# A change to a kernel

A Trainium2 kernel in raw Bass. Each change is traced through the code before it is run; then its result is given, and at the end why.

## The kernel

This version passes the check below. Parts that the changes do not touch are left out, as marked.

~~~python
# ... lines 1 to 7 stand in the diff
    H, T = x.shape[0] // B, x.shape[1]
    KH = H // P
    ITEMS = 2
    PT = ITEMS * T
    IC = KH * T
    PAIRS = B // ITEMS
    CHUNKS = shared.shape[0] // P
    CW = shared.shape[1]
    QUARTERS = experts.shape[0] // (E * P)
    QC = CHUNKS // QUARTERS
    QW = QC * CW
    ROUTED = ITEMS * 2 * QUARTERS
    PER_S = ROUTED // CHUNKS
    STEPS = CHUNKS + ROUTED
    LORA_SCALE = 32.0 / 16.0
    MIX = 1.0 / 12.0
    GATE, UP, DOWN = 0, H, 2 * H
    BIAS_AT, MIX_AT, LOGITS_AT = 0, KH, KH + B
    A_AT = LOGITS_AT + B * E
    B_AT = A_AT + H
    assert small.shape == (P, B_AT + H) and PT == 512 and QC * T == PT and CW == 3 * H
    LAG = 2
    HB = 3
    RAW = 4
    SPLIT = 4
# ... lines 33 to 39 stand in the diff
            return LEAD + r
        return (PER_S + 1) * (r // PER_S) + 1 + r % PER_S
    def earlier(it):
        return not isinstance(it, int) or it >= 1
    KINDS = []
    for j in range(CHUNKS):
# ... lines 46 to 60 stand in the diff
    ctx = ExitStack()
    with ctx:
        def sb(name, shape, dt=F32):
            return ctx.enter_context(nc.sbuf_tensor(name, shape, dt))
        def sem(name):
            return ctx.enter_context(nc.semaphore(name))
        x_in = sb("x_in", [P, ITEMS * IC])
        x_hi, x_lo = sb("x_hi", [P, ITEMS * IC], F32R), sb("x_lo", [P, ITEMS * IC], F32R)
        small_in = sb("small_in", [P, B_AT + H])
        bias, mix = small_in[:, BIAS_AT:MIX_AT], sb("mix", [P, B])
        a_raw, b_raw = small_in[:, A_AT:B_AT], small_in[:, B_AT:B_AT + H]
        a_hi, a_lo = sb("a_hi", [P, H], F32R), sb("a_lo", [P, H], F32R)
        mixed_b_hi, mixed_b_lo = sb("mixed_b_hi", [P, 2 * H], F32R), sb("mixed_b_lo", [P, 2 * H], F32R)
        base = sb("base", [P, KH * H])
        w0 = sb("w0", [P, 2, KH * H])
        mixed_b = w0[:, 0, :]
        w0_hi, w0_lo = sb("w0_hi", [P, 2, KH * H], F32R), sb("w0_lo", [P, 2, KH * H], F32R)
# ... lines 78 to 83 stand in the diff
        top = sb("top", [P, B, TOP])
        top_e = sb("top_e", [P, B, TOP], U32)
        share, share_mix, route_w = (sb(n, [P, B, 2]) for n in ("share", "share_mix", "route_w"))
        idle = sb("idle", [P, T], BF16)
        s_raw = sb("s_raw", [P, CW])
        s_hi, s_lo = sb("s_hi", [P, CHUNKS, CW], F32R), sb("s_lo", [P, CHUNKS, CW], F32R)
        w_raw = sb("w_raw", [P, RAW, QW])
# ... lines 91 to 96 stand in the diff
            return ctx.enter_context(nc.psum_tensor(name, [P, PT], F32))
        gate_ps = [bank(f"gate_ps{i}") for i in range(2)]
# ... lines 99 to 110 stand in the diff
        routing = sem("routing")
        shifted_exp = sem("shifted_exp")
        top_done = sem("top_done")
# ... lines 114 to 119 stand in the diff
        lora_ready = sem("lora_ready")
        w0_done, w0_hi_done, w0_lo_done = sem("w0_done"), sem("w0_hi_done"), sem("w0_lo_done")
        l0_ready = sem("l0_ready")
        x1_done, x1_hi_done, x1_lo_done = sem("x1_done"), sem("x1_hi_done"), sem("x1_lo_done")
        s_hi_done, s_lo_done = sem("s_hi_done"), sem("s_lo_done")
        w_hi_done, w_lo_done = sem("w_hi_done"), sem("w_lo_done")
        gate_ready, up_ready, gelu_done = sem("gate_ready"), sem("up_ready"), sem("gelu_done")
        hid_done, hid_hi_done, hid_lo_done = sem("hid_done"), sem("hid_hi_done"), sem("hid_lo_done")
        down_done = sem("down_done")
        out_ready = sem("out_ready")
        y_done = sem("y_done")
        y_stored = [sem(f"y_stored{m}") for m in range(KH)]
        x_v = x.rearrange("(b k p) t -> p (b k) t", p=P, k=KH)
        outT_v = outT.rearrange("(k p) t -> p k t", p=P)
        def parity(it):
            return it % 2 if isinstance(it, int) else it & 1
        def x1_item(tile, it, i):
            return tile[:, cols(parity(it) * (ITEMS * IC) + i * IC, IC)]
        def x1_chunk(tile, it, i, k):
            return tile[:, cols(parity(it) * (ITEMS * IC) + i * IC + k * T, T)]
        def x1_pair(tile, it, k):
            v = tile[:].rearrange("p (n t) -> p n t", t=T)
            start = parity(it) * (ITEMS * KH) + k
            if isinstance(start, int):
                return v[:, start:start + (ITEMS - 1) * KH + 1:KH, :]
            return v[:, bass.DynSlice(start, ITEMS, KH), :]
        def cols(start, n):
            return slice(start, start + n) if isinstance(start, int) else bass.ds(start, n)
        def s_landing(j):
            return w_raw[:, RAW - 1, (j - 1) * CW:j * CW] if 1 <= j < LEAD else s_raw[:]
        block = ctx.enter_context(nc.Block())
        @block.sync
        def _(sp):
            numbers = top_e[:].rearrange("p b n -> p (b n)")
            def load_x(it):
                sp.wait_ge(x1_done, it * ITEMS)
                sp.dma_start(x_in[:].rearrange("p (n t) -> p n t", t=T),
                             x_v[:, cols(it * (ITEMS * KH), ITEMS * KH), :]).then_inc(x_loaded, 16)
            def load_shared(j):
                if j < LEAD:
                    sp.dma_start(s_landing(j), shared[j * P:(j + 1) * P, :]).then_inc(lead_s_loaded[j], 16)
# ... lines 161 to 166 stand in the diff
                    sp.dma_start(outT_v[:, m, cols(it * PT, PT)], y[:, m, :]).then_inc(y_stored[m], 16)
            def load_pair(it, first=False, last=False):
                for r in range(ROUTED):
                    if r == RAW + AHEAD and not first:
                        store_y(it - 1)
                    if r == RAW and not last:
                        load_x(it + 1)
                    item, choice = r // (2 * QUARTERS), r // QUARTERS % 2
                    if r % QUARTERS == 0:
                        if first:
                            sp.wait_ge(chosen, ITEMS if r == 0 else B)
                        e = sp.value_load(numbers[0:1, cols(it * (ITEMS * TOP) + item * TOP + choice, 1)],
                                          min_val=0, max_val=E - 1)
                        row = sp.snap(e * (QUARTERS * P))
                    if first and r == RAW - 1:
                        sp.wait_ge(s_lo_done, LEAD)
                    if not first or r >= RAW:
                        sp.wait_ge(w_lo_done, it * ROUTED + (r - RAW + 1))
                    sp.dma_start(w_raw[:, r % RAW, :], experts[bass.ds(row + (r % QUARTERS) * P, P), :]) \
# ... lines 186 to 197 stand in the diff
            with sp.Fori(1, PAIRS - 1) as it:
                load_pair(it)
            load_pair(PAIRS - 1, last=True)
            store_y(PAIRS - 1)
            for m in range(KH):
                sp.wait_ge(y_stored[m], 16 * PAIRS)
        @block.gpsimd
# ... lines 205 to 222 stand in the diff
            def x_part(it, i):
                if earlier(it):
                    act.wait_ge(x_loaded, 16 * it)
                    act.wait_ge(l0_ready, it * ITEMS)
                else:
                    act.wait_ge(first_x_loaded[i], 16)
# ... lines 229 to 237 stand in the diff
                nc.scalar.activation(x1_item(x1_hi, it, i), x1_item(x1, it, i), ACT.Copy).then_inc(x1_hi_done, 1)
            def shared_part(j):
                if j < LEAD:
                    act.wait_ge(lead_s_loaded[j], 16)
# ... lines 242 to 247 stand in the diff
                    act.wait_ge(down_done, it * STEPS + (step_of(r - SPLIT, first=not earlier(it)) + 1))
                elif not known_free:
                    act.wait_ge(down_done, it * STEPS + (step_of(r - SPLIT + ROUTED) + 1 - STEPS))
                nc.scalar.activation(w_hi[:, r % SPLIT, :], w_raw[:, r % RAW, :], ACT.Copy).then_inc(w_hi_done, 1)
            def pair(it, first=False, last=False):
                for s, (is_shared, n) in enumerate(kinds_of(it)):
                    act.wait_ge(gate_ready, it * STEPS + (s + 1))
                    if not first or s >= 2:
                        act.wait_ge(hid_done, it * STEPS + (s - 1))
                    nc.scalar.activation(gelu[:, s % 2, :], gate_ps[s % 2][:], ACT.Gelu_apprx_tanh) \
                      .then_inc(gelu_done, 1)
                    if first and (is_shared or n + AHEAD < ROUTED):
                        for shared_one, one in parts_made_at(s):
                            if shared_one:
                                shared_part(one)
                            else:
                                quarter_part(0, one, known_free=True)
                    elif is_shared:
                        pass
                    elif n + AHEAD < ROUTED:
                        quarter_part(it, n + AHEAD)
                    elif not last:
                        quarter_part(it + 1, n + AHEAD - ROUTED)
                    act.wait_ge(hid_done, it * STEPS + (s + 1))
# ... lines 272 to 277 stand in the diff
                                mixed_b_part(it + 1, i)
                                x_part(it + 1, i)
                            if s == W_STEP + i:
                                w0_part(it + 1, i)
                            if s == X1_STEP + i:
# ... lines 283 to 303 stand in the diff
            pair(PAIRS - 1, last=True)
        @block.vector
        def _(dve):
            route_n = [0]
            def link(ins):
                route_n[0] += 1
                ins.then_inc(routing, 1)
                dve.wait_ge(routing, route_n[0])
            def over_e(t):
                return t[:].broadcast_to([P, B, E])
            def route_shift():
                link(nc.vector.tensor_reduce(top_logit[:], logits, AX.X, ALU.max))
                link(nc.vector.tensor_tensor(shifted[:], logits, over_e(top_logit), ALU.subtract))
            def softmax():
                dve.wait_ge(shifted_exp, 1)
                link(nc.vector.tensor_reduce(total[:], shifted[:], AX.X, ALU.add))
                link(nc.vector.reciprocal(total[:], total[:]))
                link(nc.vector.tensor_tensor(prob[:], shifted[:], over_e(total), ALU.mult))
            def choose(items):
                for b in items:
                    nc.vector.max(top[:, b, :], prob[:, b, :]).then_inc(top_done, 1)
                for b in items:
                    dve.wait_ge(top_done, b + 1)
                    nc.vector.max_index(top_e[:, b, :], top[:, b, :], prob[:, b, :]).then_inc(chosen, 1)
            def weigh():
                link(nc.vector.tensor_tensor(both[:], top[:, :, 0:1], top[:, :, 1:2], ALU.add))
                link(nc.vector.reciprocal(both[:], both[:]))
                link(nc.vector.tensor_tensor(share[:], top[:, :, 0:2], both[:].broadcast_to([P, B, 2]), ALU.mult))
                link(nc.vector.tensor_scalar(share_mix[:], share[:], 1.0 - MIX, None, ALU.mult))
                link(nc.vector.scalar_tensor_tensor(route_w[:], share[:], MIX, share_mix[:], ALU.mult, ALU.add))
            weight_of = route_w[:].rearrange("p b n -> p (b n)")
            def lo_part(out, value, hi):
                return nc.vector.tensor_tensor(out, value, hi.bitcast(F32), ALU.subtract)
            def x_part(it, i):
                dve.wait_ge(x_hi_done, it * ITEMS + (i + 1))
# ... lines 339 to 350 stand in the diff
            def w0_make(it, i):
                dve.wait_ge(lora_ready, it * ITEMS + (i + 1))
                nc.vector.tensor_tensor(w0[:, i, :], l0_ps[i][:], base[:], ALU.add).then_inc(w0_done, 1)
            def w0_part(it, i):
                dve.wait_ge(w0_hi_done, it * ITEMS + (i + 1))
                lo_part(w0_lo[:, i, :], w0[:, i, :], w0_hi[:, i, :]).then_inc(w0_lo_done, 1)
            def x1_make(it, i):
                dve.wait_ge(l0_ready, it * ITEMS + (i + 1))
                for m in range(KH):
                    ins = nc.vector.scalar_tensor_tensor(
                        x1_chunk(x1, it, i, m), l0_ps[i][:, m * T:(m + 1) * T], bias[:, m:m + 1],
                        x_in[:, i * IC + m * T:i * IC + (m + 1) * T], ALU.add, ALU.add)
                ins.then_inc(x1_done, 1)
            def x1_part(it, i):
                dve.wait_ge(x1_hi_done, it * ITEMS + (i + 1))
                lo_part(x1_item(x1_lo, it, i), x1_item(x1, it, i), x1_item(x1_hi, it, i)).then_inc(x1_lo_done, 1)
# ... lines 367 to 372 stand in the diff
            def residual(it, m):
                if m < KH - 1:
                    dve.wait_ge(out_ready, it * (KH - 1) + (m + 1))
                else:
                    dve.wait_ge(down_done, it * STEPS + STEPS)
                if earlier(it):
                    dve.wait_ge(y_stored[m], 16 * it)
                nc.vector.tensor_tensor(y[:, m, :].rearrange("p (i t) -> p i t", t=T),
                                        out_ps[m][:].rearrange("p (i t) -> p i t", t=T), x1_pair(x1, it, m),
                                        ALU.add).then_inc(y_done, 1)
            def pair(it, first=False, last=False):
                for s, (is_shared, n) in enumerate(kinds_of(it)):
                    dve.wait_ge(gelu_done, it * STEPS + (s + 1))
                    dve.wait_ge(up_ready, it * STEPS + (s + 1))
                    if not first or s >= 2:
                        dve.wait_ge(hid_lo_done, it * STEPS + (s - 1))
                    if is_shared:
                        ins = nc.vector.tensor_tensor(hid[:, s % 2, :], gelu[:, s % 2, :], up_ps[s % 2][:], ALU.mult)
                    else:
                        w = weight_of[:, cols(it * 4 + n // QUARTERS, 1)]
                        ins = nc.vector.scalar_tensor_tensor(hid[:, s % 2, :], gelu[:, s % 2, :], w, up_ps[s % 2][:],
                                                             ALU.mult, ALU.mult)
                    ins.then_inc(hid_done, 1)
                    if s == LAG - 1 and not first:
                        for m in range(KH):
                            residual(it - 1, m)
                    if first and (is_shared or n + AHEAD < ROUTED):
                        for shared_one, one in parts_made_at(s):
                            if shared_one:
                                shared_part(one)
                            else:
                                quarter_part(0, one)
                    elif is_shared:
                        pass
                    elif n + AHEAD < ROUTED:
                        quarter_part(it, n + AHEAD)
                    elif not last:
# ... lines 410 to 415 stand in the diff
                                mixed_b_make(it + 1, i)
                                mixed_b_part(it + 1, i)
                                x_part(it + 1, i)
                            if s == W_STEP + i:
                                w0_make(it + 1, i)
                                w0_part(it + 1, i)
# ... lines 422 to 452 stand in the diff
            pair(PAIRS - 1, last=True)
            for m in range(KH):
                residual(PAIRS - 1, m)
        @block.tensor
        def _(pe):
            def product(out, w, x, start, stop):
                (wh, wl), (xh, xl) = w, x
                nc.tensor.matmul(out, wl, xh, start=start, stop=False)
                nc.tensor.matmul(out, wh, xl, start=False, stop=False)
                return nc.tensor.matmul(out, wh, xh, start=False, stop=stop)
            def lora(it):
                if earlier(it):
                    pe.wait_ge(x1_done, it * ITEMS)
                for i in range(ITEMS):
                    pe.wait_ge(mixed_b_hi_done, it * ITEMS + (i + 1))
                    pe.wait_ge(mixed_b_lo_done, it * ITEMS + (i + 1))
                    b = slice(i * H, (i + 1) * H)
                    for k in range(KH):
                        a = slice(k * P, (k + 1) * P)
# ... lines 472 to 477 stand in the diff
                    pe.wait_ge(x_lo_done, it * ITEMS + (i + 1))
                    pe.wait_ge(w0_hi_done, it * ITEMS + (i + 1))
                    pe.wait_ge(w0_lo_done, it * ITEMS + (i + 1))
                    for m in range(KH):
                        for k in range(KH):
                            w = slice(k * H + m * P, k * H + (m + 1) * P)
                            c = slice(i * IC + k * T, i * IC + (k + 1) * T)
                            ins = product(l0_ps[i][:, m * T:(m + 1) * T], (w0_hi[:, i, w], w0_lo[:, i, w]),
                                          (x_hi[:, c], x_lo[:, c]), k == 0, k == KH - 1)
                    ins.then_inc(l0_ready, 1)
            def step_products(it, s):
                is_shared, n = kinds_of(it)[s]
                if is_shared:
                    return s_hi[:, n, :], s_lo[:, n, :], [
                        (0, slice(0, PT), lambda k: (x1_pair(x1_hi, it, k), x1_pair(x1_lo, it, k)))]
                i = n // (2 * QUARTERS)
                return w_hi[:, n % SPLIT, :], w_lo[:, n % SPLIT, :], [
                    (c * CW, slice(c * T, (c + 1) * T),
                     lambda k: (x1_chunk(x1_hi, it, i, k), x1_chunk(x1_lo, it, i, k))) for c in range(QC)]
            def gate_up(it, s, first):
                is_shared, n = kinds_of(it)[s]
                if s == 0:
                    pe.wait_ge(x1_hi_done, it * ITEMS + ITEMS)
                    pe.wait_ge(x1_lo_done, it * ITEMS + ITEMS)
# ... lines 502 to 504 left out
                elif first:
                    pe.wait_ge(s_hi_done, n + 1)
                    pe.wait_ge(s_lo_done, n + 1)
                hi, lo, groups = step_products(it, s)
                for ps, which, ready, free in ((gate_ps, GATE, gate_ready, gelu_done), (up_ps, UP, up_ready, hid_done)):
                    if not first or s >= 2:
                        pe.wait_ge(free, it * STEPS + (s - 1))
                    for at, out, x in groups:
                        for k in range(KH):
                            w = slice(at + which + k * P, at + which + (k + 1) * P)
                            ins = product(ps[s % 2][:, out], (hi[:, w], lo[:, w]), x(k), k == 0, k == KH - 1)
                    ins.then_inc(ready, 1)
            def first_gate_up():
# ... lines 518 to 523 stand in the diff
                        for k in range(KH):
                            w = slice(which + k * P, which + (k + 1) * P)
                            ins = product(ps[0][:, i * T:(i + 1) * T], (s_hi[:, 0, w], s_lo[:, 0, w]),
                                          (x1_chunk(x1_hi, 0, i, k), x1_chunk(x1_lo, 0, i, k)), k == 0, k == KH - 1)
                        if i == ITEMS - 1:
                            ins.then_inc(ready, 1)
            def down(it, s):
                is_shared, n = kinds_of(it)[s]
                pe.wait_ge(hid_hi_done, it * STEPS + (s + 1))
                pe.wait_ge(hid_lo_done, it * STEPS + (s + 1))
                if is_shared:
                    hi, lo, parts, width, at = s_hi[:, n, :], s_lo[:, n, :], 1, PT, 0
# ... lines 536 to 541 stand in the diff
                    for c in range(parts):
                        w = slice(c * CW + DOWN + m * P, c * CW + DOWN + (m + 1) * P)
                        h = slice(c * width, (c + 1) * width)
                        ins = product(out_ps[m][:, at:at + width], (hi[:, w], lo[:, w]),
                                      (hid_hi[:, s % HB, h], hid_lo[:, s % HB, h]), s == 0,
                                      s == STEPS - 1 and c == parts - 1)
                    if m == KH - 1:
                        ins.then_inc(down_done, 1)
                    elif s == STEPS - 1:
                        ins.then_inc(out_ready, 1)
            def pair(it, first=False, last=False):
                for s in range(STEPS):
                    if first and s == 0:
                        first_gate_up()
                    else:
                        gate_up(it, s, first)
                    if s >= LAG:
                        down(it, s - LAG)
                    elif not first:
# ... lines 561 to 578 stand in the diff
                down(PAIRS - 1, s)
def kernel(**inputs):
    import numpy as np
    import concourse.bacc as bacc
    from concourse.bass_utils import run_bass_kernel_spmd
    P = 128
    a = {k: np.asarray(v) for k, v in inputs.items()}
    B, T, H = a["x"].shape
    E, R, C = a["L0_cond_As"].shape
    I = a["L1_cond_shared_gate"].shape[1]
    K, CH, QUARTERS = H // P, I // P, 4
    def chunks(gate, up, down):
        n = gate.shape[0]
        g, u = (w.reshape(n, K, P, CH, P).transpose(0, 3, 2, 1, 4).reshape(n, CH, P, K * P) for w in (gate, up))
        return np.concatenate([g, u, down.reshape(n, CH, P, H)], axis=3)
    w = chunks(a["L1_cond_skill_gate"], a["L1_cond_skill_up"], a["L1_cond_skill_down"])
    QC = CH // QUARTERS
    w = w.reshape(E, QUARTERS, QC, P, 3 * H).transpose(0, 1, 3, 2, 4).reshape(E * QUARTERS * P, QC * 3 * H)
# ... lines 597 to 602 stand in the diff
            np.tile(a["cond_8"].reshape(1, B * E), (P, 1)),
            a["L0_cond_As"].reshape(E * R, C),
            a["L0_cond_Bs"].transpose(0, 2, 1).reshape(E * R, H),
        ], axis=1),
        "base_wT": a["L0_cond_W_base"].T,
        "experts": w,
        "shared": s,
    }
    arrays = {k: np.ascontiguousarray(v) for k, v in arrays.items()}
    nc = bacc.Bacc("TRN2", target_bir_lowering=False, num_devices=1)
    args = [nc.dram_tensor(k, v.shape, mybir.dt.from_np(v.dtype), kind="ExternalInput").ap()
            for k, v in arrays.items()]
    out = nc.dram_tensor("outT", (H, B * T), mybir.dt.float32, kind="ExternalOutput").ap()
    cond_resid_kernel(nc, *args, out, B, E)
    r = run_bass_kernel_spmd(nc, [arrays], core_ids=[0])
    return np.ascontiguousarray(r.results[0]["outT"].T).reshape(B, T, H)
~~~

## The check

Each version is built for the chip and then run in the instruction-level simulator with its race detector on. The run must end, and the outputs must be finite and agree with the reference within bounds. A version can fail by a data race, a semaphore race, a deadlock, NaN or inf, wrong values, a read of memory that it has not written, or a refusal by the build. The simulator fills memory that was never written with NaN and refuses most reads of bytes that still belong to an earlier tile.

## Change 1, to the kernel above

~~~diff
--- before.py
+++ after.py
@@ -1,7 +1,7 @@
 from contextlib import ExitStack
 import concourse.bass as bass
 from concourse import mybir
-def cond_resid_kernel(nc, x, small, base_wT, experts, shared, outT, B, E):
+def cond_resid_kernel(nc, x, a_T, small, base_wT, experts, shared, outT, B, E):
     F32, F32R, BF16, U32 = mybir.dt.float32, mybir.dt.float32r, mybir.dt.bfloat16, mybir.dt.uint32
     ALU, ACT, AX = mybir.AluOpType, mybir.ActivationFunctionType, mybir.AxisListType
     P = 128
@@ -33,7 +33,8 @@
     AHEAD = 2
     TOP = 8
     WARM = 18
-    LEAD = 3
+    LEAD = 2
+    A_STEP = 2
     X_STEP, LORA_STEP, W_STEP, L0_STEP, X1_STEP = 3, 6, 8, 11, 13
     def step_of(r, first=False):
         if first and r < LEAD * PER_S:
@@ -46,15 +47,13 @@
         KINDS += [(True, j)] + [(False, j * PER_S + i) for i in range(PER_S)]
     MIXED = LEAD + LEAD * PER_S
     FIRST_KINDS = [(True, j) for j in range(LEAD)] + [(False, r) for r in range(LEAD * PER_S)] + KINDS[MIXED:]
-    assert len(FIRST_KINDS) == STEPS and KINDS[MIXED] == (True, LEAD) and LEAD * CW <= CW + QW
+    assert len(FIRST_KINDS) == STEPS and KINDS[MIXED] == (True, LEAD) and LEAD - 1 <= QC
     def kinds_of(it):
         return FIRST_KINDS if isinstance(it, int) and it == 0 else KINDS
     def parts_made_at(s):
         is_shared, n = FIRST_KINDS[s]
-        if s == 0:
-            return [(True, 1), (True, 2)]
         if s < LEAD:
-            return [(False, s - 1)]
+            return [(False, s)]
         if is_shared:
             return [(True, n + 1)] if n + 1 < CHUNKS else []
         return [(False, n + AHEAD)] + ([(True, LEAD)] if n == LEAD else [])
@@ -78,6 +77,12 @@
         x1 = sb("x1", [P, 2 * ITEMS * IC])
         x1_hi, x1_lo = sb("x1_hi", [P, 2 * ITEMS * IC], F32R), sb("x1_lo", [P, 2 * ITEMS * IC], F32R)
         table = sb("table", [P, 4])
+        aT_raw = w0[:, 1, 0:H]
+        base_hi, base_lo = w0_hi[:, 0, :], w0_lo[:, 0, :]
+        b_hi, b_lo = w0_hi[:, 1, 0:H], w0_lo[:, 1, 0:H]
+        aT_hi, aT_lo = w0_hi[:, 1, H:2 * H], w0_lo[:, 1, H:2 * H]
+        h_hi, h_lo = mixed_b_hi, mixed_b_lo
+        ident = x1_hi[:, ITEMS * IC:ITEMS * IC + P]
         logits = small_in[:, LOGITS_AT:A_AT].rearrange("p (b e) -> p b e", e=E)
         shifted, prob = sb("shifted", [P, B, E]), sb("prob", [P, B, E])
         top_logit, total, both = (sb(n, [P, B, 1]) for n in ("top_logit", "total", "both"))
@@ -91,6 +96,7 @@
         w_hi, w_lo = sb("w_hi", [P, SPLIT, QW], F32R), sb("w_lo", [P, SPLIT, QW], F32R)
         gelu = sb("gelu", [P, 2, PT])
         hid = sb("hid", [P, 2, PT])
+        sb("hid_offset", [P, 48])
         hid_hi, hid_lo = sb("hid_hi", [P, HB, PT], F32R), sb("hid_lo", [P, HB, PT], F32R)
         y = sb("y", [P, KH, PT])
         def bank(name):
@@ -99,12 +105,16 @@
         up_ps = [bank(f"up_ps{i}") for i in range(2)]
         out_ps = [bank(f"out_ps{m}") for m in range(KH)]
         l0_ps = [bank(f"l0_ps{i}") for i in range(ITEMS)]
+        h_ps = [gate_ps[1][:, 0:T], up_ps[1][:, 0:T]]
+        first_x1_ps = [[l0_ps[i][:, 0:T], out_ps[i][:, 0:T]] for i in range(ITEMS)]
         small_loaded = sem("small_loaded")
         base_loaded = sem("base_loaded")
         first_x_loaded = [sem(f"first_x_loaded{i}") for i in range(ITEMS)]
         x_loaded = sem("x_loaded")
+        aT_loaded = sem("aT_loaded")
         lead_s_loaded = [sem(f"lead_s_loaded{j}") for j in range(LEAD)]
         s_loaded = sem("s_loaded")
+        ident_set = sem("ident_set")
         w_loaded = [sem(f"w_loaded{i}") for i in range(RAW)]
         idle_set = sem("idle_set")
         table_set = sem("table_set")
@@ -114,6 +124,10 @@
         chosen = sem("chosen")
         mix_scaled = sem("mix_scaled")
         a_hi_done, a_lo_done = sem("a_hi_done"), sem("a_lo_done")
+        aT_hi_done, aT_lo_done = sem("aT_hi_done"), sem("aT_lo_done")
+        b_hi_done, b_lo_done = sem("b_hi_done"), sem("b_lo_done")
+        first_half_ready = sem("first_half_ready")
+        first_half_hi_done, first_half_lo_done = sem("first_half_hi_done"), sem("first_half_lo_done")
         x_hi_done, x_lo_done = sem("x_hi_done"), sem("x_lo_done")
         mixed_b_done = sem("mixed_b_done")
         mixed_b_hi_done, mixed_b_lo_done = sem("mixed_b_hi_done"), sem("mixed_b_lo_done")
@@ -161,6 +175,9 @@
                 else:
                     sp.wait_ge(s_lo_done, 1 if j == LEAD else j)
                     sp.dma_start(s_landing(j), shared[j * P:(j + 1) * P, :]).then_inc(s_loaded, 16)
+            def load_first_x(i):
+                sp.dma_start(x_in[:, i * IC:(i + 1) * IC].rearrange("p (k t) -> p k t", t=T),
+                             x_v[:, i * KH:(i + 1) * KH, :]).then_inc(first_x_loaded[i], 16)
             def store_y(it):
                 for m in range(KH):
                     sp.wait_ge(y_done, it * KH + (m + 1))
@@ -186,12 +203,13 @@
                       .then_inc(w_loaded[r % RAW], 16)
                     if first and r % PER_S == PER_S - 1 and LEAD <= 1 + r // PER_S < CHUNKS:
                         load_shared(1 + r // PER_S)
+            load_first_x(0)
+            sp.dma_start(aT_raw.rearrange("p (k n) -> p k n", k=KH), a_T.rearrange("(k p) n -> p k n", p=P)) \
+              .then_inc(aT_loaded, 16)
             sp.dma_start(small_in[:], small).then_inc(small_loaded, 16)
-            for i in range(ITEMS):
-                sp.dma_start(x_in[:, i * IC:(i + 1) * IC].rearrange("p (k t) -> p k t", t=T),
-                             x_v[:, i * KH:(i + 1) * KH, :]).then_inc(first_x_loaded[i], 16)
             sp.dma_start(base[:].rearrange("p (k n) -> p k n", k=KH), base_wT.rearrange("(k p) n -> p k n", p=P)) \
               .then_inc(base_loaded, 16)
+            load_first_x(1)
             for j in range(LEAD):
                 load_shared(j)
             load_pair(0, first=True)
@@ -205,18 +223,15 @@
         def _(pool):
             nc.gpsimd.memset(table[:], 0.0).then_inc(table_set, 1)
             nc.gpsimd.memset(idle[:], 0.0).then_inc(idle_set, 1)
-            for i in range(ITEMS):
-                pool.wait_ge(x_hi_done, i + 1)
-                c = slice(i * IC, (i + 1) * IC)
-                nc.gpsimd.tensor_tensor(x_lo[:, c], x_in[:, c], x_hi[:, c].bitcast(F32), ALU.subtract) \
-                  .then_inc(x_lo_done, 1)
-            pool.wait_ge(s_hi_done, 1)
-            nc.gpsimd.tensor_tensor(s_lo[:, 0, :], s_raw[:], s_hi[:, 0, :].bitcast(F32), ALU.subtract) \
-              .then_inc(s_lo_done, 1)
+            pool.wait_ge(idle_set, 1)
+            nc.gpsimd.affine_select(ident, idle[:, 0:P], [[1, P]], ALU.not_equal, 1.0, base=0, channel_multiplier=-1) \
+              .then_inc(ident_set, 1)
         @block.scalar
         def _(act):
             def mixed_b_part(it, i):
-                if earlier(it):
+                if isinstance(it, int) and it == 1:
+                    act.wait_ge(l0_ready, ITEMS)
+                else:
                     act.wait_ge(lora_ready, it * ITEMS)
                 nc.scalar.activation(mixed_b_hi[:, i * H:(i + 1) * H], b_raw, ACT.Copy,
                                      scale=mix[:, cols(it * ITEMS + i, 1)]).then_inc(mixed_b_hi_done, 1)
@@ -229,9 +244,8 @@
                 nc.scalar.activation(x_hi[:, i * IC:(i + 1) * IC], x_in[:, i * IC:(i + 1) * IC], ACT.Copy) \
                   .then_inc(x_hi_done, 1)
             def w0_part(it, i):
-                act.wait_ge(w0_done, it * ITEMS + (i + 1))
-                if earlier(it):
-                    act.wait_ge(l0_ready, it * ITEMS)
+                act.wait_ge(w0_done, it * ITEMS + (i + 1 - ITEMS))
+                act.wait_ge(l0_ready, it * ITEMS)
                 nc.scalar.activation(w0_hi[:, i, :], w0[:, i, :], ACT.Copy).then_inc(w0_hi_done, 1)
             def x1_part(it, i):
                 act.wait_ge(x1_done, it * ITEMS + (i + 1))
@@ -242,6 +256,20 @@
                 else:
                     act.wait_ge(s_loaded, 16 * (j - LEAD + 1))
                 nc.scalar.activation(s_hi[:, j, :], s_landing(j), ACT.Copy).then_inc(s_hi_done, 1)
+            def first_h_part(i):
+                act.wait_ge(lora_ready, i + 1)
+                nc.scalar.activation(h_hi[:, i * H:(i + 1) * H], h_ps[i], ACT.Copy, scale=mix[:, i:i + 1]) \
+                  .then_inc(mixed_b_hi_done, 1)
+            def first_x1_part(i, m):
+                act.wait_ge(*((l0_ready, i + 1) if m else (first_half_ready, i + 1)))
+                nc.scalar.activation(x1_chunk(x1_hi, 0, i, m), first_x1_ps[i][m], ACT.Identity, bias=bias[:, m:m + 1]) \
+                  .then_inc(x1_hi_done if m else first_half_hi_done, 1)
+            def first_x1_make(i):
+                for m in range(KH):
+                    act.wait_ge(*((x1_lo_done, i + 1) if m else (first_half_lo_done, i + 1)))
+                    ins = nc.scalar.activation(x1_chunk(x1, 0, i, m), first_x1_ps[i][m], ACT.Identity,
+                                               bias=bias[:, m:m + 1])
+                ins.then_inc(x1_done, 1)
             def quarter_part(it, r, known_free=False):
                 act.wait_ge(w_loaded[r % RAW], it * (16 * ROUTED // RAW) + 16 * (r // RAW + 1))
                 if r >= SPLIT:
@@ -272,6 +300,8 @@
                     if not first or s >= HB:
                         act.wait_ge(down_done, it * STEPS + (s - HB + 1))
                     nc.scalar.activation(hid_hi[:, s % HB, :], hid[:, s % 2, :], ACT.Copy).then_inc(hid_hi_done, 1)
+                    if first and s == A_STEP:
+                        nc.scalar.activation(a_hi[:], a_raw, ACT.Copy).then_inc(a_hi_done, 1)
                     if not last:
                         for i in range(ITEMS):
                             if s == X_STEP + i:
@@ -283,21 +313,28 @@
                                 x1_part(it + 1, i)
             act.wait_ge(table_set, 1)
             nc.scalar.activation(table[:, 0:1], table[:, 1:2], ACT.Exp)
+            x_part(0, 0)
+            act.wait_ge(aT_loaded, 16)
+            nc.scalar.activation(aT_hi, aT_raw, ACT.Copy).then_inc(aT_hi_done, 1)
             act.wait_ge(small_loaded, 16)
-            nc.scalar.activation(a_hi[:], a_raw, ACT.Copy).then_inc(a_hi_done, 1)
-            act.wait_ge(mix_scaled, 1)
-            for i in range(ITEMS):
-                mixed_b_part(0, i)
-            x_part(0, 0)
+            nc.scalar.activation(b_hi, b_raw, ACT.Copy).then_inc(b_hi_done, 1)
+            act.wait_ge(base_loaded, 16)
+            nc.scalar.activation(base_hi, base[:], ACT.Copy).then_inc(w0_hi_done, ITEMS)
             act.wait_ge(routing, 2)
             nc.scalar.activation(shifted[:], shifted[:], ACT.Exp).then_inc(shifted_exp, 1)
+            act.wait_ge(mix_scaled, 1)
+            first_h_part(0)
             x_part(0, 1)
-            for i in range(ITEMS):
-                w0_part(0, i)
+            for m in range(KH):
+                first_x1_part(0, m)
+            first_h_part(1)
             shared_part(0)
             nc.scalar.activation(table[:, 2:3], table[:, 3:4], ACT.Gelu_apprx_tanh)
+            for m in range(KH):
+                first_x1_part(1, m)
+            shared_part(1)
             for i in range(ITEMS):
-                x1_part(0, i)
+                first_x1_make(i)
             pair(0, first=True)
             with act.Fori(1, PAIRS - 1) as it:
                 pair(it)
@@ -339,12 +376,11 @@
                 c = slice(i * IC, (i + 1) * IC)
                 lo_part(x_lo[:, c], x_in[:, c], x_hi[:, c]).then_inc(x_lo_done, 1)
             def mixed_b_make(it, i):
-                if earlier(it):
-                    dve.wait_ge(w0_hi_done, it * ITEMS)
+                dve.wait_ge(w0_hi_done, it * ITEMS)
                 nc.vector.tensor_scalar(mixed_b[:, i * H:(i + 1) * H], b_raw, mix[:, cols(it * ITEMS + i, 1)], None,
                                         ALU.mult).then_inc(mixed_b_done, 1)
             def mixed_b_part(it, i):
-                dve.wait_ge(mixed_b_done, it * ITEMS + (i + 1))
+                dve.wait_ge(mixed_b_done, it * ITEMS + (i + 1 - ITEMS))
                 dve.wait_ge(mixed_b_hi_done, it * ITEMS + (i + 1))
                 c = slice(i * H, (i + 1) * H)
                 lo_part(mixed_b_lo[:, c], mixed_b[:, c], mixed_b_hi[:, c]).then_inc(mixed_b_lo_done, 1)
@@ -367,6 +403,16 @@
             def shared_part(j):
                 dve.wait_ge(s_hi_done, j + 1)
                 lo_part(s_lo[:, j, :], s_landing(j), s_hi[:, j, :]).then_inc(s_lo_done, 1)
+            def first_h_part(i):
+                dve.wait_ge(mixed_b_hi_done, i + 1)
+                c = slice(i * H, (i + 1) * H)
+                nc.vector.scalar_tensor_tensor(h_lo[:, c], h_ps[i], mix[:, i:i + 1], h_hi[:, c].bitcast(F32),
+                                               ALU.mult, ALU.subtract).then_inc(mixed_b_lo_done, 1)
+            def first_x1_part(i, m):
+                dve.wait_ge(*((x1_hi_done, i + 1) if m else (first_half_hi_done, i + 1)))
+                nc.vector.scalar_tensor_tensor(x1_chunk(x1_lo, 0, i, m), first_x1_ps[i][m], bias[:, m:m + 1],
+                                               x1_chunk(x1_hi, 0, i, m).bitcast(F32), ALU.add, ALU.subtract) \
+                  .then_inc(x1_lo_done if m else first_half_lo_done, 1)
             def quarter_part(it, r):
                 dve.wait_ge(w_hi_done, it * ROUTED + (r + 1))
                 lo_part(w_lo[:, r % SPLIT, :], w_raw[:, r % RAW, :], w_hi[:, r % SPLIT, :]).then_inc(w_lo_done, 1)
@@ -410,6 +456,12 @@
                         quarter_part(it + 1, n + AHEAD - ROUTED)
                     dve.wait_ge(hid_hi_done, it * STEPS + (s + 1))
                     lo_part(hid_lo[:, s % HB, :], hid[:, s % 2, :], hid_hi[:, s % HB, :]).then_inc(hid_lo_done, 1)
+                    if first and s == 0:
+                        choose(range(ITEMS, B))
+                        weigh()
+                    if first and s == A_STEP:
+                        dve.wait_ge(a_hi_done, 1)
+                        lo_part(a_lo[:], a_raw, a_hi[:]).then_inc(a_lo_done, 1)
                     if not last:
                         for i in range(ITEMS):
                             if s == X_STEP + i:
@@ -422,31 +474,29 @@
                             if s == X1_STEP + i:
                                 x1_make(it + 1, i)
                                 x1_part(it + 1, i)
+            x_part(0, 0)
+            dve.wait_ge(aT_hi_done, 1)
+            lo_part(aT_lo, aT_raw, aT_hi).then_inc(aT_lo_done, 1)
             dve.wait_ge(small_loaded, 16)
             nc.vector.tensor_scalar(mix[:], small_in[:, MIX_AT:LOGITS_AT], LORA_SCALE, None, ALU.mult) \
               .then_inc(mix_scaled, 1)
+            route_shift()
+            dve.wait_ge(w0_hi_done, ITEMS)
+            lo_part(base_lo, base[:], base_hi).then_inc(w0_lo_done, ITEMS)
+            dve.wait_ge(b_hi_done, 1)
+            lo_part(b_lo, b_raw, b_hi).then_inc(b_lo_done, 1)
             dve.wait_ge(mix_scaled, 1)
-            for i in range(ITEMS):
-                mixed_b_make(0, i)
-            dve.wait_ge(a_hi_done, 1)
-            lo_part(a_lo[:], a_raw, a_hi[:]).then_inc(a_lo_done, 1)
-            mixed_b_part(0, 0)
-            route_shift()
-            mixed_b_part(0, 1)
-            dve.wait_ge(base_loaded, 16)
-            dve.wait_ge(mixed_b_lo_done, ITEMS)
-            for i in range(ITEMS):
-                w0_make(0, i)
-            for i in range(ITEMS):
-                w0_part(0, i)
+            first_h_part(0)
             softmax()
+            x_part(0, 1)
             choose(range(ITEMS))
-            x1_make(0, 0)
-            x1_part(0, 0)
-            x1_make(0, 1)
-            x1_part(0, 1)
-            choose(range(ITEMS, B))
-            weigh()
+            for m in range(KH):
+                first_x1_part(0, m)
+            first_h_part(1)
+            shared_part(0)
+            for m in range(KH):
+                first_x1_part(1, m)
+            shared_part(1)
             pair(0, first=True)
             with dve.Fori(1, PAIRS - 1) as it:
                 pair(it)
@@ -472,6 +522,33 @@
                         ins = product(l0_ps[i][:, k * H:(k + 1) * H], (a_hi[:, a], a_lo[:, a]),
                                       (mixed_b_hi[:, b], mixed_b_lo[:, b]), True, True)
                     ins.then_inc(lora_ready, 1)
+            def first_h(i):
+                pe.wait_ge(x_hi_done, i + 1)
+                pe.wait_ge(x_lo_done, i + 1)
+                for k in range(KH):
+                    a, c = slice(k * P, (k + 1) * P), slice(i * IC + k * T, i * IC + (k + 1) * T)
+                    ins = product(h_ps[i], (aT_hi[:, a], aT_lo[:, a]), (x_hi[:, c], x_lo[:, c]), k == 0, k == KH - 1)
+                ins.then_inc(lora_ready, 1)
+            def first_x_and_base(i):
+                for m in range(KH):
+                    c = slice(i * IC + m * T, i * IC + (m + 1) * T)
+                    nc.tensor.matmul(first_x1_ps[i][m], ident, x_lo[:, c], start=True, stop=False)
+                    nc.tensor.matmul(first_x1_ps[i][m], ident, x_hi[:, c], start=False, stop=False)
+                pe.wait_ge(w0_hi_done, ITEMS)
+                pe.wait_ge(w0_lo_done, ITEMS)
+                for m in range(KH):
+                    for k in range(KH):
+                        w = slice(k * H + m * P, k * H + (m + 1) * P)
+                        c = slice(i * IC + k * T, i * IC + (k + 1) * T)
+                        product(first_x1_ps[i][m], (base_hi[:, w], base_lo[:, w]), (x_hi[:, c], x_lo[:, c]), False, False)
+            def first_lora(i):
+                pe.wait_ge(mixed_b_hi_done, i + 1)
+                pe.wait_ge(mixed_b_lo_done, i + 1)
+                h = slice(i * H, (i + 1) * H)
+                for m in range(KH):
+                    w = slice(m * P, (m + 1) * P)
+                    product(first_x1_ps[i][m], (b_hi[:, w], b_lo[:, w]), (h_hi[:, h], h_lo[:, h]), False, True) \
+                        .then_inc(l0_ready if m else first_half_ready, 1)
             def layer0(it):
                 for i in range(ITEMS):
                     pe.wait_ge(x_hi_done, it * ITEMS + (i + 1))
@@ -518,6 +595,8 @@
                 pe.wait_ge(s_hi_done, 1)
                 pe.wait_ge(s_lo_done, 1)
                 for i in range(ITEMS):
+                    pe.wait_ge(first_half_hi_done, i + 1)
+                    pe.wait_ge(first_half_lo_done, i + 1)
                     pe.wait_ge(x1_hi_done, i + 1)
                     pe.wait_ge(x1_lo_done, i + 1)
                     for ps, which, ready in ((gate_ps, GATE, gate_ready), (up_ps, UP, up_ready)):
@@ -536,6 +615,8 @@
                 else:
                     i = n // (2 * QUARTERS)
                     hi, lo, parts, width, at = w_hi[:, n % SPLIT, :], w_lo[:, n % SPLIT, :], QC, T, i * T
+                if s == 0 and not earlier(it):
+                    pe.wait_ge(x1_done, ITEMS)
                 for m in range(KH):
                     if s == 0 and earlier(it):
                         pe.wait_ge(y_done, it * KH + (m + 1 - KH))
@@ -561,18 +642,30 @@
                         down(it - 1, s - LAG + STEPS)
                     if not last:
                         if s == LORA_STEP:
+                            if first:
+                                pe.wait_ge(a_hi_done, 1)
+                                pe.wait_ge(a_lo_done, 1)
                             lora(it + 1)
                         if s == L0_STEP:
                             layer0(it + 1)
+            def keep_busy(n):
+                for _ in range(n):
+                    nc.tensor.matmul(out_ps[0][:, 0:T], idle[:, 0:P], idle[:], start=True, stop=True)
             pe.wait_ge(idle_set, 1)
-            for _ in range(WARM):
-                nc.tensor.matmul(out_ps[0][:, 0:T], idle[:, 0:P], idle[:], start=True, stop=True)
-            pe.wait_ge(a_hi_done, 1)
-            pe.wait_ge(a_lo_done, 1)
-            lora(0)
-            layer0(0)
+            keep_busy(WARM)
+            pe.wait_ge(aT_hi_done, 1)
+            pe.wait_ge(aT_lo_done, 1)
+            first_h(0)
+            pe.wait_ge(ident_set, 1)
+            first_x_and_base(0)
+            pe.wait_ge(b_hi_done, 1)
+            pe.wait_ge(b_lo_done, 1)
+            first_lora(0)
+            first_h(1)
+            first_x_and_base(1)
+            first_lora(1)
             pair(0, first=True)
-            with pe.Fori(1, PAIRS - 1) as it:
+            for it in range(1, PAIRS - 1):
                 pair(it)
             pair(PAIRS - 1, last=True)
             for s in range(STEPS - LAG, STEPS):
@@ -597,6 +690,7 @@
     s = chunks(*(a[f"L1_cond_shared_{n}"][None] for n in ("gate", "up", "down"))).reshape(CH * P, 3 * H)
     arrays = {
         "x": a["x"].transpose(0, 2, 1).reshape(B * H, T),
+        "a_T": a["L0_cond_As"].reshape(E * R, C).T,
         "small": np.concatenate([
             a["L0_cond_b_base"].reshape(K, P).T,
             np.repeat(a["cond_8"].T, R, axis=0),
~~~

### Trace

1. Hunks in order.
- Signature gains `a_T`; `LEAD` 3→2; `A_STEP = 2`; the assert and `parts_made_at` change.
- Aliases: `aT_raw`, `base_hi/lo`, `b_hi/lo`, `aT_hi/lo` in `w0`, `w0_hi`, `w0_lo`; `h_hi/lo` in `mixed_b_hi`, `mixed_b_lo`; `ident` in the parity-1 part of `x1_hi`. A 48-column `hid_offset` is added.
- PSUM aliases: `h_ps` in `gate_ps[1]`, `up_ps[1]`; `first_x1_ps` in `l0_ps[i]`, `out_ps[i]`. New semaphores follow.
- SP: load order, `load_first_x`, the `a_T` load.
- Pool: the lo parts go, `affine_select` writes `ident`.
- ACT and DVE: new first-pair prologue, shifted wait counts, `a_hi`/`a_lo` at step 2, `choose(range(ITEMS, B))` and `weigh()` after step 0.
- PE: `first_h`, `first_x_and_base`, `first_lora`, new waits, and `Fori` becomes a Python `range`.
- Host: `a_T` is added second, matching the signature.

2. Shapes. `lora` writes `l0_ps[i][:, k*H:(k+1)*H]`, and `QC * T == PT`, `PT = 2*T = 512` give T=256, QC=2. With QUARTERS=4, CHUNKS=8, ROUTED=16, PER_S=2, STEPS=24. H=256 and KH=2 fit the 512-column bank and the two-entry `first_x1_ps[i]`. `a_T` is [256,128] and lands as [128,2,128] in the 256 columns of `aT_raw`. The host's blocks at `A_AT`/`B_AT` have E*R=128 rows.

3. Algebra. `first_h` contracts channels, giving A·x on 128 rows; ACT scales by `mix[:, i]`, per row; `first_lora` contracts those rows with `b`. `first_x_and_base` adds x through `ident`, with base. ACT adds bias. The sum equals base·x + B(mix·A x) + x + bias, the same as `x1_make`. The select value is j−p: not equal keeps the 0 of `idle`, equal fills 1.0, so `ident` is an identity. Bank flags: `start=True` only on the first ident product of each bank, and the two m live in different banks, so no group clears another's bits.

4. SBUF total, since it is near the limit. Fixed bytes: x_in and its halves 12288; small without its B terms 2056; a 2048; mixed_b 4096; base 2048; w0 12288; x1 24576; table 16; idle 512; s_raw 3072; s halves 49152; w_raw 24576; w halves 49152; gelu and hid 8192; offset 192; hid halves 12288; y 4096. Sum 210648. The rest is 108·B + 12·B·E. `LORA_SCALE = 32.0 / 16.0` suggests R=16, E=8; B=8 would add 1632, giving 212280, under about 208 KiB. B is not printed; only 192 bytes were added, so just a narrow range of B·E would break it.

5. Prologue order, is there a cycle? ACT: x_hi(0), aT_hi, b_hi, base_hi, exp after `routing` 2, h(0) after `lora_ready` 1, x_hi(1), x1 parts 0, h(1), shared 0, x1 parts 1, shared 1, make. DVE: x_lo(0), aT_lo, mix, two links, base_lo, b_lo, h_lo(0), softmax, x_lo(1), choose, x1_lo 0, h_lo(1), shared 0, x1_lo 1, shared 1. PE: h(0), base(0), lora(0), h(1), base(1), lora(1). h(1) needs `x_lo_done` 2, which DVE reaches after `shifted_exp`, already given by ACT. No wait points forward into a blocked engine. No cycle.

6. PSUM readers. `h_ps[0]` is read by ACT, then by DVE after `mixed_b_hi_done`. `gate_up(0,1)` reuses banks `gate_ps[1]`/`up_ps[1]` with no free wait, as s=1; is that a collision? `first_lora(1)` already waited `mixed_b_hi_done` and `mixed_b_lo_done` at 2, so both readers finished. `first_x1_ps`: ACT hi, DVE after hi, ACT `first_x1_make` after lo, so no two engines share a bank. While ACT reads `l0_ps[0]`, PE may write `out_ps[0]`, another bank. `down(0,0)` writes `out_ps` after `pe.wait_ge(x1_done, ITEMS)`, and `lora(1)` waits the same count. Closed.

7. Aliased SBUF. `w0_part(1,i)` on ACT overwrites base_hi, b_hi, aT_hi after `l0_ready` ≥ 2, raised by the last product of `first_lora(1)`; the Trainium skill says matmuls complete in program order, so all reads are over. DVE's lo halves follow through `w0_hi_done` 3 and 4. `mixed_b_hi` overwrites `h_hi` under `l0_ready, ITEMS`. `aT_raw` is overwritten by `w0_make(1,1)`; DVE earlier waited `aT_hi_done` for ACT's read, and its own read in the `aT_lo` part is covered by the wait for `lora_ready` 4, since PE waited `aT_lo_done` before it raised `lora_ready`. `ident` is overwritten by x1_part(1,0), behind `x1_done` 3, hence `l0_ready` 3, hence PE past its ident products. x_in reload waits `x1_done` 2, which follows all x_in readers through the lo parts.

8. Counts. `w0_hi_done` gets 2 from base_hi, so pair 1 waits 3, 4. `w0_done` and `mixed_b_done` start at 0, and the new `- ITEMS` gives 1, 2 for it=1 and 3, 4 for it=2. `lora_ready` 2, then 3, 4. `x1_hi_done` and `x1_lo_done` rise only for m=1, so 2. `x1_done` now has two producers: ACT for pair 0, DVE later. Could DVE's increments satisfy the wait for 2? `x1_make(1,0)` needs `l0_ready` 3, after PE's wait for 2 in `lora(1)`. Ordered. The two `then_inc(..., ITEMS)` step by 2 on a compute instruction. The Trainium skill gives compute increments as 1, while `then_inc` takes a number and nothing printed refuses 2; this remains a small risk.

9. LEAD=2 schedule. FIRST_KINDS: S0,S1,r0..r3, then KINDS[6]=S2. Made at s=0: r0; s=1: r1; s=2: r2; s=3: r3; s=4: r4 and S2; s=5: r5; s=6: S3; s=7: r6. Each piece precedes its use: r0 at step 2, S2 at step 6. `r4` on ACT waits `down_done` 3, from down(2), which PE issues at s=4 after gate_up(4), whose r2 was made at s=2. SP: r=3 waits `s_lo_done` 2 (the landing of S1 in slot 3), then loads S2 after 1; r=4 waits `x1_done` 2 and `chosen` B, met at DVE step 0, whose quarter r0 needed only `chosen` 2; r=5 then loads S3 after `s_lo_done` 3 at s=4, and r6 is needed at s=7. r=7 loads S4 after S3's lo at s=6, before s=9. No cycle.

10. `weigh()` at step 0 precedes the first `weight_of` read at step 2, and its links wait for each producer. `a_hi`/`a_lo` come at step 2; PE waits for them before `lora(1)` at step 6.

11. Unrolled PE. With it=1, `down(it - 1, 22)` now uses FIRST_KINDS, equal to KINDS beyond entry 6, so steps 22 and 23 agree. `x1_pair` takes its integer branch. `earlier(1)` is true, so `y_done` waits remain. Middle and last pairs give the same counts as the loop.

12. Operands. `h_ps` or `first_x1_ps` is the only PSUM input of each DVE instruction; Pool touches only SBUF; `bias` is loaded under `small_loaded` on ACT and DVE. Residual reads ACT's `x1` behind `down_done` or `out_ready`, which follow PE's `x1_done` wait.

13. Weighing. No fault was found on a printed line. The riskiest access is the reuse of `out_ps` for first-layer sums, closed by `pe.wait_ge(x1_done, ITEMS)`. Remaining doubts are the increment of 2, the bf16-to-float32r select on Pool, and the tight SBUF. The forecast is a pass.

Verdict before the run: it passes the check (chance of passing: 83 in 100).

### Result

The version passed the check. It also gave the right result on a Trainium2 chip.

## Why change 1 passed

A near version failed with a data race:

~~~text
PsumBankConflict: PSUM bank conflict (core 0): DVE READ(l0_ps1) and the earlier Activation READ(l0_ps1) both use PSUM bank 7, partitions 0-31, and nothing orders them: the earlier instruction is Activation instruction #19 and engine DVE is only synchronized with Activation instructions through #14.
Prior Instruction I-707 : ACT Activation out=[dt.float32@x1_set+512:[[2048, 128], [1, 256]]] in=[dt.float32@l0_ps1_set:[[512, 128], [1, 256]], dt.float32@small_in_set:[[586, 128], [1, 1]], 1, 0] func=ActivationFunctionType.Identity 
[cut]
~~~

From that version to this one:

~~~diff
--- before.py
+++ after.py
@@ -267,4 +267,5 @@
             def first_x1_make(i):
                 for m in range(KH):
+                    act.wait_ge(*((x1_lo_done, i + 1) if m else (first_half_lo_done, i + 1)))
                     ins = nc.scalar.activation(x1_chunk(x1, 0, i, m), first_x1_ps[i][m], ACT.Identity,
                                                bias=bias[:, m:m + 1])
~~~

The first pair's layer sums now stay in PSUM and are read three times per bank: `first_x1_part` on ACT (hi), `first_x1_part` on DVE (lo), then `first_x1_make` on ACT (full value). The first two are ordered by `first_half_hi_done` or `x1_hi_done`. For i=1 the third holds only through `act.wait_ge(*((x1_lo_done, i + 1) if m else (first_half_lo_done, i + 1)))`.

The near version lacks exactly that line. Its message names ACT instruction #19, reading `l0_ps1` and writing `x1` at offset 512. That is i=1, m=0, since `i * IC` is 512. The DVE read is likely `first_x1_part(1, 0)`. DVE knew ACT only through #14, and ACT's `shared_part(1)` waits for a load, not for DVE, so nothing ordered the two reads.

The rule, from the message and the PSUM page of the Trainium skill, is that two engines must not access one bank and quadrant at the same time, reads against reads included. With the line, ACT's last read follows DVE's.

The same wait lets `x1_done` stand for both readers: `lora(1)` and `down(0, 0)` wait for 2 before PE rewrites `l0_ps` and `out_ps`. The passing version also ran correctly on the chip; no chip run of the near version is shown.

The trace in hindsight. The forecast was right. Step 6 decided it: "ACT hi, DVE after hi, ACT `first_x1_make` after lo" is the order that the near version lacks. Step 13 ranked PE's rewrite of `out_ps` as riskiest; its `x1_done` wait covers ACT's last read there, while DVE's read is also covered by PE's waits for `first_half_lo_done` and `x1_lo_done` in `first_gate_up`. 

Step 4 guessed B and E. The near message prints a `small_in` row of 586, so 2 + B + B·E + 512 = 586 and B·(1+E) = 72, which B=8 and E=8 satisfy. The sum of 212280 bytes then stands. The result settles the doubts of step 13: the increment of `ITEMS`, the select on Pool and the space all passed.

To carry over. When a change keeps a sum in PSUM and lets ScalarE and VectorE each read it, check that every later read by one engine waits for the other's read of that bank, because two reads also conflict.
